# A change to a kernel

A Trainium2 kernel in raw Bass. Each change is traced through the code before it is run; then its result is given, and at the end why.

## The inputs

The reference program's inputs, by name, type and shape:

~~~text
x: float32 [32, 64, 256]
ctx_1024: float32 [32, 64, 128]
fside_BxSx2_0: float32 [32, 64, 2]
L0_xattn_Wq: float32 [256, 256]
L0_xattn_Wkv: float32 [128, 512]
L0_xattn_Wout: float32 [256, 256]
L0_xattn_bout: float32 [256]
L0_ffn_W1: float32 [1024, 256]
L0_ffn_b1: float32 [1024]
L0_ffn_W2: float32 [256, 1024]
L0_ffn_b2: float32 [256]
L0_ffn_s_act1: float32 [1]
L0_ffn_s_act2: float32 [1]
~~~

## The kernel

This version passes the check below. Parts that the changes do not touch are left out, as marked.

~~~python
import numpy as np
BATCH, SEQ, DIM, CTX = 32, 64, 256, 128
HEADS = 32
HD = DIM // HEADS
FFN = 1024
TOK = BATCH * SEQ
P = 128
TILES = TOK // P
GROUPS = 4
HG = HEADS // GROUPS
WIDE = 512
WT = WIDE // P
NWIDE = TOK // WIDE
CHUNK = 256
NCHUNK = TOK // CHUNK
KD = DIM // P
FT = FFN // P
# ... lines 18 to 20 left out
def _build(nc, t):
    import concourse.bass as bass
    from concourse import mybir
    f32, f16, bf16 = mybir.dt.float32, mybir.dt.float16, mybir.dt.bfloat16
    ALU = mybir.AluOpType
    ACT = mybir.ActivationFunctionType
    AX = mybir.AxisListType
    ReduceOp = bass.bass_isa.ReduceOp
    EPS = 1e-5
    ROUND = 1.5 * 2.0 ** 23
    SMIN, SMAX = -8.0, 7.0
    UMAX = 15.0
    QOFF = 128.0
    I32 = 2.0 ** 31
# ... lines 35 to 38 left out
    SM_SCALE = float(1.0 / np.sqrt(HD).astype(np.float32))
    def sb(name, shape, dt=f32):
        return nc.alloc_sbuf_tensor(name, shape, dt)
    def sem(name):
        return nc.alloc_semaphore(name)
    proj_or_probs = sb("proj_or_probs", [P, KD * TOK])
    trig_or_ffn = sb("trig_or_ffn", [P, 2 * TOK])
    prod_or_out = sb("prod_or_out", [P, 4 * WIDE])
# ... lines 47 to 51 left out
    x_sb = sb("x_sb", [P, TILES, DIM])
    ctxT = ctx_or_p32[:, :]
    pos_sb = sb("pos_sb", [P, TILES, 2])
# ... lines 55 to 67 stand in the diff
    b1 = sb("b1", [P, FT])
    b2 = sb("b2", [1, DIM])
    s12 = sb("s12", [P, 2])
# ... lines 71 to 76 left out
    bnst = sb("bnst", [P, TILES, 6])
    mv = sb("mv", [P, TILES, 2])
    ve = sb("ve", [P, TILES])
    rstd = sb("rstd", [P, TILES])
    nmr = sb("nmr", [P, TILES])
    mhalf = sb("mhalf", [P, TILES])
# ... lines 83 to 89 left out
    qk = sb("qk", [P, 2, 2 * GROUPS, HG, CHUNK], f16)
# ... lines 91 to 98 left out
    p_hi, p_lo = (proj_or_probs[:, i * TOK:(i + 1) * TOK].bitcast(f16).rearrange("p (b n) -> p b n", b=2)
                  for i in range(2))
    vmov = xln_or_v[:, :].bitcast(f16).rearrange("p (b u n) -> p b u n", b=2, u=2)
# ... lines 102 to 113 stand in the diff
    SW, ISW, C12, IC12, IS12, UA = (sc[:, 2 * i:2 * i + 2] for i in range(6))
    b1i = sb("b1i", [P, FT])
    b1u = sb("b1u", [P, FT])
    b2i = proj_w_or_b[0:1, 0:DIM]
    neg128 = sb("neg128", [P, 1], bf16)
    r2 = proj_w_or_b[0:1, DIM:2 * DIM]
    r2p = proj_w_or_b[0:1, 512:896].bitcast(bf16).rearrange("p (i n) -> p i n", i=3)
    r2rows = proj_w_or_b[0:3, 896:1024].bitcast(bf16)
    ones3 = sb("ones3", [3, P], bf16)
    qk_scr = nc.dram_tensor("qk_scr", [2 * GROUPS, HG, 16, TOK], f16).ap()
    ksw_scr = nc.dram_tensor("ksw_scr", [GROUPS, P, TOK], f16).ap()
    ps = nc.alloc_psum_tensor("ps", [P, 8, 512], f32)
    ld_ctx0 = sem("ld_ctx0")
    ld_pos, ld_ctx, ld_x0, ld_x, ld_wv, ld_wqk, ld_misc, ld_wf = (
# ... lines 128 to 130 left out
    bn_ok, ag_ok = sem("bn_ok"), sem("ag_ok")
    rs_ok, xqa_ok, xqb_ok = sem("rs_ok"), sem("xqa_ok"), sem("xqb_ok")
    trig_arg, trig_ok, trigT_ps, trigT_sb, tab_ps, tab_sb = (
        sem(n) for n in ("trig_arg", "trig_ok", "trigT_ps", "trigT_sb", "tab_ps", "tab_sb"))
    v_ps, vhi_ok, vlo_ok = sem("v_ps"), sem("vhi_ok"), sem("vlo_ok")
    consts_ok = sem("consts_ok")
    var_ok, rstd_ok, nmr_ok, xln_ok, xT_ps, xT_sb = (
        sem(n) for n in ("var_ok", "rstd_ok", "nmr_ok", "xln_ok", "xT_ps", "xT_sb"))
    proj_ps = [sem("q_ps"), sem("k_ps")]
    prod_half, rot_half = sem("prod_half"), sem("rot_half")
    hi_ok = [sem("qhi_ok"), sem("khi_ok")]
    lo_ok = [sem("qlo_ok"), sem("klo_ok")]
    scr_ok = sem("scr_ok")
    zeros_ok = sem("zeros_ok")
    ld_chunk = [sem("ld_chunk0"), sem("ld_chunk1")]
    s_ps, s_red = sem("s_ps"), sem("s_red")
    m_ps, m_sb, m_row = sem("m_ps"), sem("m_sb"), sem("m_row")
    st_ps, exp_ok, plo_dve, plo_pool = sem("st_ps"), sem("exp_ok"), sem("plo_dve"), sem("plo_pool")
    vm_ok = sem("vm_ok")
# ... lines 150 to 162 stand in the diff
    LD_MISC = 16 * 6
# ... lines 164 to 169 stand in the diff
        return None if isinstance(it, int) and it == 0 else (it - 1, j - lag + 4)
    with nc.Block() as block:
        @block.sync
        def _(sp):
            sp.dma_start(pos_sb[:, :, :], t["pos"].rearrange("(n p) c -> p n c", p=P)).then_inc(ld_pos, 16)
            sp.dma_start(x_sb[:, 0:WT, :], x_tiles[:, 0:WT, :]).then_inc(ld_x0, 16)
            sp.dma_start(ctxT[:, 0:WIDE], t["ctxT"][:, 0:WIDE]).then_inc(ld_ctx0, 16)
            sp.dma_start(x_sb[:, WT:TILES, :], x_tiles[:, WT:TILES, :]).then_inc(ld_x, 16)
# ... lines 178 to 183 stand in the diff
            sp.dma_start(b2[:, :], t["b2"].rearrange("(a n) -> a n", a=1)).then_inc(ld_misc, 16)
            for i in range(2):
                sp.dma_start(s12[:, i:i + 1], t[f"s{i + 1}"].rearrange("(a n) -> a n", a=1).to_broadcast([P, 1])
                             ).then_inc(ld_misc, 16)
            def store_scratch(n):
                tok = slice(n * WIDE, (n + 1) * WIDE)
                for w in (1, 0):
                    sp.wait_ge(hi_ok[w], n + 1)
                    sp.wait_ge(lo_ok[w], n + 1)
# ... lines 193 to 199 left out
            def load_chunk(tok0, b):
# ... lines 201 to 206 left out
                sp.dma_start(qst[:, b, :, :], q_rows[:, :, tk]).then_inc(s, 16)
                sp.dma_start(kst[:, b, :, :], k_rows[:, :, tk]).then_inc(s, 16)
                sp.dma_start(ksw[:, b, :, :], ksw_scr.rearrange("g r t -> r g t")[:, :, tk]).then_inc(s, 16)
            store_scratch(0)
            sp.wait_ge(zeros_ok, 4)
            load_chunk(0, 0)
            for n in range(1, NWIDE):
                store_scratch(n)
# ... lines 215 to 222 stand in the diff
            def loads(it, last):
                left1, left0, mx0, mx2 = (sp.snap(sp.to_reg(v)) if not isinstance(it, int) else v for v in
                                          (GROUPS * 4 * it, GROUPS * (4 * it + 2), 4 * it + 1, 4 * it + 3))
                if not (isinstance(it, int) and it == 0):
                    sp.wait_ge(st_ps, left1)
# ... lines 228 to 240 left out
            sp.wait_ge(r2_ok, 3)
            for i in range(3):
# ... lines 243 to 261 stand in the diff
                        pool.wait_ge(prod_half, 4 * n + 2 * o + h + 1)
                        nc.gpsimd.tensor_tensor(rot[w][:, h * WIDE:(h + 1) * WIDE], prod[:, 2 * h, :],
                                                prod[:, 2 * h + 1, :], op).then_inc(rot_half, 1)
# ... lines 265 to 274 stand in the diff
            pool.wait_ge(xT_ps, KD * NWIDE)
            pool.memset(xln_or_v[:, :], 0.0).then_inc(dch2, 1)
            rotate(3)
            pool.wait_ge(dch2, 1)
            pool.wait_ge(lo_ok[0], NWIDE)
# ... lines 280 to 290 left out
            def v_copy(it, j):
# ... lines 292 to 295 left out
                for b in range(2):
                    for part, v in ((0, v_hi), (1, v_lo)):
# ... lines 298 to 301 left out
                        last = nc.gpsimd.tensor_copy(dst, src)
                last.then_inc(vm_ok, 1)
            def low_part(it, ph):
                for g in (1, 3):
                    pool.wait_ge(exp_ok, GROUPS * (4 * it + ph) + g + 1)
                    cols = slice(512 * g, 512 * g + 512)
                    nc.gpsimd.tensor_tensor(p_lo[:, ph % 2, cols], p32[:, g, :], p_hi[:, ph % 2, cols],
                                            ALU.subtract).then_inc(plo_pool, 1)
            def step(it, j):
# ... lines 311 to 336 stand in the diff
                act.wait_ge(v_ps, r + 1)
                nc.scalar.activation(v_hi[:, r * WT:(r + 1) * WT, :].rearrange("p n d -> p (n d)"),
                                     ps[:, 6:8, :].rearrange("p b n -> p (b n)"), ACT.Copy).then_inc(vhi_ok, 1)
            def xT_copy(n):
                for k in range(KD):
                    act.wait_ge(xT_ps, KD * n + k + 1)
                    nc.scalar.activation(xT[:, k, ds(n * WIDE, WIDE)], ps[:, k, :], ACT.Copy).then_inc(xT_sb, 1)
            def norm1(n):
                if isinstance(n, int) and n < 2:
                    act.wait_ge(nmr_ok, n + 1)
                if not (isinstance(n, int) and n == 0):
                    act.wait_ge(xT_ps, KD * n)
                for i in range(WT):
                    ins = nc.scalar.activation(
                        xln[:, i, :], x_sb[:, ds(n * WT + i, 1), :].rearrange("p o d -> p (o d)"), ACT.Identity,
                        scale=rstd[:, ds(n * WT + i, 1)], bias=nmr[:, ds(n * WT + i, 1)])
                ins.then_inc(xln_ok, 1)
            def high_part(n):
                for w in (1, 0):
                    act.wait_ge(rot_half, 4 * n + 4 - 2 * w)
                    if not (isinstance(n, int) and n == 0):
                        act.wait_ge(scr_ok, STORES * n)
# ... lines 359 to 385 stand in the diff
                    act.wait_ge(st_ps, GROUPS * p + g + 1)
                    if not (isinstance(it, int) and p < 1):
                        act.wait_ge((plo_dve, plo_pool)[g % 2], 2 * p - 1 + g // 2)
# ... lines 389 to 392 left out
                    nc.scalar.activation(p_hi[:, ph % 2, 512 * g:512 * g + 512], src, ACT.Exp,
                                         scale=SM_SCALE).then_inc(exp_ok, 1)
# ... lines 395 to 410 left out
            def step(it, j):
                l, m, tail = lagged(it, j, 1), lagged(it, j, 3), isinstance(it, int) and it == TAIL
                if l:
                    exps(*l, (0, 1, 2))
                if m:
                    oT_copy(*m, tail)
                if not tail:
# ... lines 418 to 423 stand in the diff
                for j in range(4):
                    step(it, j)
            for j in range(3):
# ... lines 427 to 449 stand in the diff
            chain = [0]
            def link(ins):
                chain[0] += 1
                ins.then_inc(dch, 1)
                dve.wait_ge(dch, chain[0])
# ... lines 455 to 461 left out
            link(V.tensor_scalar(k8[:, :], k8[:, :], ROUND, None, ALU.subtract))
            link(V.scalar_tensor_tensor(out=y8[:, :], in0=k8[:, :], scalar=-TWO_PI_HI, in1=y8[:, :],
                                        op0=ALU.mult, op1=ALU.add))
# ... lines 465 to 478 stand in the diff
                                       op0=ALU.add, op1=ALU.add).then_inc(ag_ok, 1)
                dve.wait_ge(ag_ok, 2 * part + 1)
                V.tensor_tensor(m[:, :, 1], m[:, :, 1], m[:, :, 1], ALU.mult)
                V.tensor_scalar(m[:, :, 0], m[:, :, 0], 0.5, None, ALU.mult)
                V.tensor_scalar(v, v, 1.0 / DIM, None, ALU.mult).then_inc(ag_ok, 1)
                dve.wait_ge(ag_ok, 2 * part + 2)
                V.scalar_tensor_tensor(out=v, in0=m[:, :, 1], scalar=0.25, in1=v,
                                       op0=ALU.mult, op1=ALU.add).then_inc(done, 1)
            def mean_over_deviation(part, first, last):
                dve.wait_ge(rstd_ok, part + 1)
                V.scalar_tensor_tensor(out=nmr[:, first:last], in0=mv[:, first:last, 0], scalar=-1.0,
                                       in1=rstd[:, first:last], op0=ALU.mult, op1=ALU.mult).then_inc(nmr_ok, 1)
            def v_low(r):
                dve.wait_ge(vhi_ok, r + 1)
                V.tensor_tensor(v_lo[:, r * WT:(r + 1) * WT, :].rearrange("p n d -> p (n d)"),
                                ps[:, 6:8, :].rearrange("p b n -> p (b n)"),
                                v_hi[:, r * WT:(r + 1) * WT, :].rearrange("p n d -> p (n d)"),
                                ALU.subtract).then_inc(vlo_ok, 1)
            def k_low(n):
# ... lines 498 to 503 stand in the diff
                    for h in range(2):
                        if not (isinstance(n, int) and n == 0 and o == 0):
                            dve.wait_ge(rot_half, 4 * n + 2 * o + h - 1)
                        for eo, trg in ((0, h), (1, 1 - h)):
                            ins = V.tensor_tensor(prod[:, 2 * h + eo, :], ps[:, 2 + 2 * w + eo, :],
# ... lines 509 to 515 stand in the diff
            link(V.tensor_tensor(tr, tr, trig3[:, :, 0:8], ALU.subtract))
            link(V.tensor_copy(trig3[:, :, 8:16], tr))
            link(V.tensor_tensor(tr, tr, trig3[:, :, 8:16], ALU.subtract))
            V.tensor_copy(trig3[:, :, 16:24], tr).then_inc(trig_ok, 1)
            mean_over_deviation(0, 0, WT)
            dve.wait_ge(ld_id, 32)
# ... lines 522 to 536 stand in the diff
                    dve.wait_ge(s_ps, GROUPS * p + g + 1)
                    V.tensor_reduce(nmax[:, ph % 2, HG * g:HG * g + HG],
                                    ps[:, g % 2, :].rearrange("p (h k) -> p h k", k=SEQ), AX.X, ALU.max,
                                    negate=True).then_inc(s_red, 1)
            def low_part(it, ph, g):
                dve.wait_ge(exp_ok, GROUPS * (4 * it + ph) + g + 1)
                cols = slice(512 * g, 512 * g + 512)
                V.tensor_tensor(p_lo[:, ph % 2, cols], p32[:, g, :], p_hi[:, ph % 2, cols],
                                ALU.subtract).then_inc(plo_dve, 1)
            def normalise(it, ph):
# ... lines 547 to 556 left out
                for e in range(2):
                    for q in range(2):
# ... lines 559 to 561 left out
                        ins = V.tensor_tensor(
                            on[64 * e:64 * e + 64, q, :, :].rearrange("p (b h) d -> p b h d", b=2),
                            av[:, :, :, 0:HD], rd.unsqueeze(3).to_broadcast([64, 2, HP // 2, HD]), ALU.mult)
                ins.then_inc(on_ok, 1)
            def residual(it, ph):
                p = 4 * it + ph
                dve.wait_ge(wo_ps, p + 1)
                if isinstance(it, int) and p == 0:
# ... lines 570 to 605 stand in the diff
                    normalise(*m)
                if (a := lagged(it, j, 2)):
                    low_part(*a, 2)
                if not tail:
                    reduces(it, j, (0, 1))
                if (l := lagged(it, j, 4)):
# ... lines 612 to 624 stand in the diff
                for j in range(4):
# ... lines 626 to 678 stand in the diff
            def v_round(r):
                if r:
                    pe.wait_ge(vhi_ok, r)
                    pe.wait_ge(vlo_ok, r)
                for i in range(WT):
                    tl = r * WT + i
# ... lines 685 to 695 left out
            def project(n):
                for w in (1, 0):
                    if not (isinstance(n, int) and n == 0):
                        pe.wait_ge(prod_half, 4 * n - 2 * w)
                    if w == 0:
                        pe.wait_ge(xT_sb, KD * (n + 1))
                    for eo in range(2):
                        out = ps[:, 2 + 2 * w + eo, :]
                        if w:
                            ins = T.matmul(out, wk[:, eo * P:(eo + 1) * P], ctxT[:, ds(n * WIDE, WIDE)],
                                           start=True, stop=True)
                        else:
                            for k in range(KD):
                                ins = T.matmul(out, wq[:, k, eo * P:(eo + 1) * P], xT[:, k, ds(n * WIDE, WIDE)],
                                               start=(k == 0), stop=(k == KD - 1))
                    ins.then_inc(proj_ps[w], 1)
# ... lines 712 to 718 stand in the diff
            ins.then_inc(trigT_ps, 1)
            pe.wait_ge(ld_ctx0, 16)
# ... lines 721 to 723 left out
            for i in range(8):
# ... lines 725 to 729 left out
                T.matmul(ps[:, 2 + i % 6, :], sel16[:, (i // 4) * P:(i // 4 + 1) * P],
                         trigT[:, (i % 4) * WIDE:(i % 4 + 1) * WIDE], start=True, stop=True).then_inc(tab_ps, 1)
            pe.wait_ge(ld_wqk, 32)
# ... lines 733 to 740 stand in the diff
                p, b = 4 * it + ph, ph // 2
                if gs[0] == 0:
# ... lines 743 to 807 left out
            def step(it, j):
                tail = isinstance(it, int) and it == TAIL
                l, a, o, w = (lagged(it, j, lag) for lag in (1, 2, 3, 4))
                if not tail:
                    max_logits(it, j, (0, 1))
                if w:
                    out_project(*w)
                if a:
                    attend(*a, 0)
                if not tail:
                    max_logits(it, j, (2, 3))
                if l:
                    pe.wait_ge(m_row, 16 * (4 * l[0] + l[1] + 1))
                    logits(*l, (0, 1))
                if a:
                    attend(*a, 1)
                if l:
                    logits(*l, (2,))
                if o:
                    o_transposes(*o, TILES if tail else 4 * it + j)
                if not tail:
                    max_transpose(it, j)
                if l:
                    logits(*l, (3,))
            for j in range(4):
                step(0, j)
# ... lines 834 to 849 stand in the diff
                        c = k * WIDE + i * P
# ... lines 851 to 888 stand in the diff
    from concourse.bass_utils import run_bass_kernel_spmd as _run
    a = {k: np.asarray(v) for k, v in inputs.items()}
# ... lines 891 to 924 left out
~~~

## The check

Each version is built for the chip and then run in the instruction-level simulator with its race detector on. The run must end, and the outputs must be finite and agree with the reference within bounds. A version can fail by a data race, a semaphore race, a deadlock, NaN or inf, wrong values, a read of memory that it has not written, or a refusal by the build. The simulator fills memory that was never written with NaN and refuses most reads of bytes that still belong to an earlier tile.

## Change 1, to the kernel above

~~~diff
--- before.py
+++ after.py
@@ -55,13 +55,15 @@
     ident = sb("ident", [P, P])
     ident16 = sb("ident16", [P, P], bf16)
     sel = prod_or_out[0:24, 0:2 * P]
-    hl_buf = [sb(f"hl_{n}", [P, 4 * WIDE], f16) for n in "qk"]
+    hl_or_h = sb("hl_or_h", [P, 8 * WIDE], f16)
+    hl_buf = [hl_or_h[:, i * 4 * WIDE:(i + 1) * 4 * WIDE] for i in range(2)]
     sel16 = hl_buf[0][0:24, 0:2 * P].bitcast(bf16)
     wq = proj_w_or_b[:, 0:2 * DIM].rearrange("p (k n) -> p k n", k=KD)
     wk = proj_w_or_b[:, 2 * DIM:3 * DIM]
     wv = proj_w_or_b[:, 3 * DIM:4 * DIM]
     wo = sb("wo", [P, 2, DIM])
-    w1f, w2f = (trig_or_ffn[:, i * 4 * WIDE:(i + 1) * 4 * WIDE] for i in range(2))
+    w1f = trig_or_ffn[:, 0:4 * WIDE]
+    w2f = sb("w2f", [P, 4 * WIDE])
     w1q, w2q = (rot_or_w[:, i * 2 * WIDE:(i + 1) * 2 * WIDE].bitcast(bf16).rearrange("p (k n) -> p k n", k=k)
                 for i, k in ((0, KD), (1, FT)))
     bout_b = sb("bout_b", [P, DIM])
@@ -102,12 +104,13 @@
     rden = sb("rden", [P, 2 * HP])
     on = trigT_or_o[:, 0:DIM].rearrange("p (s h d) -> p s h d", h=HP, s=2)
     oT = trigT_or_o[:, DIM:2 * DIM].rearrange("p (e s q) -> p e s q", s=2, e=2)
-    rs = sb("rs", [P, WT])
-    hq = trig_or_ffn[:, 0:TOK].bitcast(bf16).rearrange("p (f t) -> p f t", f=FT)
+    rs = sb("rs", [P, TILES])
+    rnd = sb("rnd", [P, 2])
+    hq = [b.bitcast(bf16).rearrange("p (f t) -> p f t", f=FT) for b in (trig_or_ffn[:, 0:TOK], hl_or_h[:, :])]
     xq = trig_or_ffn[:, TOK:TOK + WT * DIM].rearrange("p (n d) -> p n d", n=WT)
     xq16 = trig_or_ffn[:, 3072:3584].bitcast(bf16).rearrange("p (n d) -> p n d", n=WT)
     xqT = trig_or_ffn[:, 3584:4096].bitcast(bf16).rearrange("p (k t) -> p k t", k=KD)
-    outt = prod_or_out[:, 0:WT * DIM].rearrange("p (n d) -> p n d", n=WT)
+    outt = prod_or_out[:, :].rearrange("p (b n d) -> p b n d", b=2, n=WT)
     wmax = sb("wmax", [P, 2])
     wmaxa = sb("wmaxa", [P, 2])
     sc = sb("sc", [P, 16])
@@ -150,13 +153,14 @@
     av_ps, on_ok, rd_ok = sem("av_ps"), sem("on_ok"), sem("rd_ok")
     ot_ps, ot_sb = sem("ot_ps"), sem("ot_sb")
     wo_ps, xb_ok, x1_ok = sem("wo_ps"), sem("xb_ok"), sem("x1_ok")
-    wm_ok, wma_ok, isw_ok, wr_ok, wq_ok, bu_ok = (
-        sem(n) for n in ("wm_ok", "wma_ok", "isw_ok", "wr_ok", "wq_ok", "bu_ok"))
+    wm_ok, wma_ok, isw_ok, wr_ok, wu_ok, wq_ok, bu_ok = (
+        sem(n) for n in ("wm_ok", "wma_ok", "isw_ok", "wr_ok", "wu_ok", "wq_ok", "bu_ok"))
+    ld_w2, st_ok = sem("ld_w2"), sem("st_ok")
     r2_ps, r2_ok, r2_ld = sem("r2_ps"), sem("r2_ok"), sem("r2_ld")
     var2_ok, rstd2_ok, xq_ok, xqT_ps, xqT_sb = (
         sem(n) for n in ("var2_ok", "rstd2_ok", "xq_ok", "xqT_ps", "xqT_sb"))
-    h_ps, h_sb, h_ok, y_ps, y_ok, out_ok = (
-        sem(n) for n in ("h_ps", "h_sb", "h_ok", "y_ps", "y_ok", "out_ok"))
+    h_ps, h_sb, h_ok, y_ps, y_ok = (sem(n) for n in ("h_ps", "h_sb", "h_ok", "y_ps", "y_ok"))
+    out_ok = [sem("out0_ok"), sem("out1_ok")]
     x_tiles = t["x"].rearrange("(n p) d -> p n d", p=P)
     out_tiles = t["out"].rearrange("(n p) d -> p n d", p=P)
     ds = bass.ds
@@ -164,6 +168,7 @@
     STORES = 16 * 4
     LOADS = 16 * (HG + 3)
     TAIL = TILES // 4
+    PARTS2 = ((0, TILES - WT), (TILES - WT, TILES))
     def lagged(it, j, lag):
         if j >= lag:
             return None if isinstance(it, int) and it == TAIL else (it, j - lag)
@@ -178,6 +183,8 @@
             sp.dma_start(ctxT[:, WIDE:TOK], t["ctxT"][:, WIDE:TOK]).then_inc(ld_ctx, 16)
             sp.dma_start(wq[:, :, :], t["wq"].rearrange("(k p) n -> p k n", p=P)).then_inc(ld_wqk, 16)
             sp.dma_start(wk[:, :], t["wk"]).then_inc(ld_wqk, 16)
+            sp.dma_start(w2f.rearrange("p (k n) -> p k n", k=FT),
+                         t["w2"].rearrange("(k p) n -> p k n", p=P)).then_inc(ld_w2, 16)
             sp.dma_start(bout_b[:, :], t["bout"].rearrange("(a n) -> a n", a=1).to_broadcast([P, DIM])).then_inc(ld_misc, 16)
             sp.dma_start(wo[:, :, :], t["wo"].rearrange("e p n -> p e n")).then_inc(ld_misc, 16)
             sp.dma_start(b1[:, :], t["b1"]).then_inc(ld_misc, 16)
@@ -215,8 +222,6 @@
             sp.wait_ge(prod_half, 4 * NWIDE)
             sp.dma_start(w1f.rearrange("p (k n) -> p k n", k=KD),
                          t["w1"].rearrange("(k p) n -> p k n", p=P)).then_inc(ld_wf, 16)
-            sp.dma_start(w2f.rearrange("p (k n) -> p k n", k=FT),
-                         t["w2"].rearrange("(k p) n -> p k n", p=P)).then_inc(ld_wf, 16)
             def max_row(it, j, copied=None):
                 sp.wait_ge(m_sb, 4 * it + j + 1 if copied is None else copied)
                 sp.dma_start(mgrp[0:P:32, j % 2, :, :], mrow[:, j % 2, :]).then_inc(m_row, 16)
@@ -243,19 +248,28 @@
                 sp.dma_start(r2rows[i:i + 1, :], r2p[0:1, i, :]).then_inc(r2_ld, 16)
             for n in range(NWIDE):
                 sp.wait_ge(y_ok, 2 * (n + 1))
-                sp.dma_start(out_tiles[:, ds(n * WT, WT), :], outt[:, :, :]).then_inc(out_ok, 16)
-                sp.wait_ge(out_ok, 16 * (n + 1))
+                sp.dma_start(out_tiles[:, n * WT:(n + 1) * WT, :], outt[:, n % 2, :, :]).then_inc(out_ok[n % 2], 16)
+            for o in out_ok:
+                sp.wait_ge(o, 16 * NWIDE // 2)
         @block.gpsimd
         def _(pool):
             pool.memset(mhalf[:, :], -0.5).then_inc(consts_ok, 1)
             pool.memset(neg128[:, :], -QOFF).then_inc(consts_ok, 1)
             pool.memset(ones3[:, :], 1.0).then_inc(consts_ok, 1)
+            pool.memset(rnd[:, 0:1], ROUND).then_inc(consts_ok, 1)
+            pool.memset(rnd[:, 1:2], -ROUND).then_inc(consts_ok, 1)
             pool.memset(ones[:, :], 1.0).then_inc(zeros_ok, 1)
             pool.memset(qk[:, 0, 0:GROUPS, :, :].bitcast(f32), 0.0).then_inc(zeros_ok, 1)
             def rstd1(part, first, last):
                 pool.wait_ge(var_ok, part + 1)
                 nc.gpsimd.tensor_tensor(rstd[:, first:last], ve[:, first:last], mhalf[:, first:last],
                                         ALU.pow).then_inc(rstd_ok, 1)
+            def max_of_weights(i, count):
+                pool.wait_ge(wm_ok, count)
+                pool.wait_ge(zeros_ok, 3)
+                nc.gpsimd.partition_all_reduce(wmaxa[:, i:i + 1], wmax[:, i:i + 1], P, ReduceOp.absmax
+                                               ).then_inc(wma_ok, 1)
+                pool.wait_ge(wma_ok, count)
             def rotate(n):
                 for o, w in enumerate((1, 0)):
                     for h, op in enumerate((ALU.subtract, ALU.add)):
@@ -265,10 +279,11 @@
                 pool.wait_ge(hi_ok[0], n + 1)
                 nc.gpsimd.tensor_tensor(hl[0][:, :, 1, :], rot[0].rearrange("p (e t) -> p e t", e=2),
                                         hl[0][:, :, 0, :], ALU.subtract).then_inc(lo_ok[0], 1)
-            pool.wait_ge(consts_ok, 3)
+            pool.wait_ge(consts_ok, 5)
             rstd1(0, 0, WT)
             pool.memset(qk[:, 0, GROUPS:, :, :].bitcast(f32), 0.0).then_inc(zeros_ok, 1)
             rstd1(1, WT, TILES)
+            max_of_weights(1, 1)
             pool.memset(qk[:, 1, :, :, :].bitcast(f32), 0.0).then_inc(zeros_ok, 1)
             for n in range(NWIDE - 1):
                 rotate(n)
@@ -311,26 +326,27 @@
                 if (l := lagged(it, j, 1)):
                     v_copy(*l)
                     pool.wait_ge(vm_ok, 4 * l[0] + l[1] + 1)
-                if isinstance(it, int) and it == 0 and j == 0:
-                    pool.wait_ge(wm_ok, 2)
-                    nc.gpsimd.partition_all_reduce(wmaxa[:, :], wmax[:, :], P, ReduceOp.absmax).then_inc(wma_ok, 1)
-                    pool.wait_ge(wma_ok, 1)
                 if l:
                     low_part(*l)
+                if isinstance(it, int) and it == 0 and j == 1:
+                    pool.wait_ge(plo_pool, 2)
+                    max_of_weights(0, 2)
             for j in range(4):
                 step(0, j)
             with pool.Fori(1, 4) as it:
                 for j in range(4):
                     step(it, j)
             step(TAIL, 0)
-            with pool.Fori(0, NWIDE) as n:
-                pool.wait_ge(var2_ok, n + 1)
-                nc.gpsimd.tensor_tensor(rstd[:, ds(n * WT, WT)], ve[:, ds(n * WT, WT)], mhalf[:, 0:WT], ALU.pow).then_inc(rstd2_ok, 1)
+            for part, (first, last) in enumerate(PARTS2):
+                pool.wait_ge(var2_ok, part + 1)
+                nc.gpsimd.tensor_tensor(rstd[:, first:last], ve[:, first:last], mhalf[:, first:last],
+                                        ALU.pow).then_inc(rstd2_ok, 1)
         @block.scalar
         def _(act):
             act.dma_start(ident[:, :], t["ident"]).then_inc(ld_id, 16)
             act.dma_start(sel[:, :], t["sel"]).then_inc(ld_id, 16)
             act.dma_start(wv[:, :], t["wv"]).then_inc(ld_wv, 16)
+            act.wait_ge(consts_ok, 5)
             act.wait_ge(trig_arg, 1)
             nc.scalar.activation(trig[:, :], y8[:, :], ACT.Sin).then_inc(trig_ok, 1)
             def v_high(r):
@@ -359,27 +375,32 @@
                     nc.scalar.activation(hl[w][:, :, 0, :], rot[w].rearrange("p (e t) -> p e t", e=2),
                                          ACT.Copy).then_inc(hi_ok[w], 1)
             norm1(0)
-            v_high(0)
+            xT_copy(0)
             act.wait_ge(trigT_ps, 1)
             nc.scalar.activation(trigT[:, :], ps[0:24, 2:4, :].bitcast(bf16).rearrange("p b n -> p (b n)"),
                                  ACT.Copy).then_inc(trigT_sb, 1)
-            xT_copy(0)
-            norm1(1)
+            v_high(0)
             for i in range(8):
                 act.wait_ge(tab_ps, i + 1)
                 nc.scalar.activation(cs[:, i // 4, (i % 4) * WIDE:(i % 4 + 1) * WIDE], ps[:, 2 + i % 6, :],
                                      ACT.Copy).then_inc(tab_sb, 1)
-            xT_copy(1)
-            norm1(2)
-            high_part(0)
-            for n in range(2, NWIDE):
+            norm1(1)
+            for n in range(1, NWIDE):
                 xT_copy(n)
                 if n + 1 < NWIDE:
                     norm1(n + 1)
-                v_high(n - 1)
+                v_high(n)
                 high_part(n - 1)
-            v_high(NWIDE - 1)
             high_part(NWIDE - 1)
+            def scale_and_round(i):
+                wf, q = ((w1f, w1q), (w2f[:, :], w2q))[i]
+                act.wait_ge(isw_ok, 2 - i)
+                nc.scalar.activation(wf, wf, ACT.Identity, scale=ISW[:, i:i + 1], bias=rnd[:, 0:1]).then_inc(wr_ok, 1)
+                act.wait_ge(wr_ok, 2 - i)
+                for w in range(2):
+                    act.wait_ge(lo_ok[w], NWIDE)
+                nc.scalar.activation(q.rearrange("p k n -> p (k n)"), wf, ACT.Identity,
+                                     bias=rnd[:, 1:2]).then_inc(wu_ok, 1)
             def exps(it, ph, gs):
                 p = 4 * it + ph
                 for g in gs:
@@ -418,6 +439,8 @@
                     max_copy(it, j)
                 if l:
                     exps(*l, (3,))
+                if isinstance(it, int) and it == 0 and j in (0, 3):
+                    scale_and_round((1, None, None, 0)[j])
             for j in range(4):
                 step(0, j)
             with act.Fori(1, TAIL) as it:
@@ -427,23 +450,23 @@
                 step(TAIL, j)
             def xqT_copy(n):
                 act.wait_ge(xqT_ps, n + 1)
+                if n:
+                    act.wait_ge(h_ps, FT * n)
                 nc.scalar.activation(xqT[:, :, :].rearrange("p k t -> p (k t)"), ps[:, 0, :].bitcast(bf16),
                                      ACT.Copy).then_inc(xqT_sb, 1)
             def hidden(n):
                 for f in range(FT):
                     act.wait_ge(h_ps, FT * n + f + 1)
-                    if f == 0 and not (isinstance(n, int) and n == 0):
-                        act.wait_ge(y_ps, 2 * n)
-                    nc.scalar.activation(hq[:, f, :], ps[:, 1 + f % 4, :], ACT.Identity, scale=UA[:, 0:1],
+                    if f == 0 and n > 1:
+                        act.wait_ge(y_ps, 2 * (n - 1))
+                    nc.scalar.activation(hq[n % 2][:, f, :], ps[:, 1 + f % 4, :], ACT.Identity, scale=UA[:, 0:1],
                                          bias=b1u[:, f:f + 1]).then_inc(h_sb, 1)
             act.wait_ge(bu_ok, 1)
             xqT_copy(0)
-            hidden(0)
-            xqT_copy(1)
-            with act.Fori(1, NWIDE - 1) as n:
+            for n in range(NWIDE):
                 hidden(n)
-                xqT_copy(n + 1)
-            hidden(NWIDE - 1)
+                if n + 1 < NWIDE:
+                    xqT_copy(n + 1)
         @block.vector
         def _(dve):
             V = nc.vector
@@ -465,14 +488,12 @@
             link(V.scalar_tensor_tensor(out=y8[:, :], in0=k8[:, :], scalar=-TWO_PI_LO, in1=y8[:, :],
                                         op0=ALU.mult, op1=ALU.add))
             V.tensor_scalar(y8[:, :], y8[:, :], PI_IN, -PI_IN, ALU.min, ALU.max).then_inc(trig_arg, 1)
-            def stats(part, first, count, done):
-                tiles = slice(first, first + count) if isinstance(first, int) else ds(first, count)
-                for i in range(count):
-                    ins = V.bn_stats(bnst[:, ds(first + i, 1), :].rearrange("p o s -> p (o s)"),
-                                     x_sb[:, ds(first + i, 1), :].rearrange("p o d -> p (o d)"))
-                ins.then_inc(bn_ok, 1)
-                dve.wait_ge(bn_ok, part + 1)
-                b, m, v = bnst[:, tiles, :], mv[:, tiles, :], ve[:, tiles]
+            def row_stats(tile):
+                V.bn_stats(bnst[:, ds(tile, 1), :].rearrange("p o s -> p (o s)"),
+                           x_sb[:, ds(tile, 1), :].rearrange("p o d -> p (o d)")).then_inc(bn_ok, 1)
+            def variance(part, first, last, rows, done):
+                dve.wait_ge(bn_ok, rows)
+                b, m, v = bnst[:, first:last, :], mv[:, first:last, :], ve[:, first:last]
                 V.tensor_tensor(m[:, :, 1], b[:, :, 1], b[:, :, 4], ALU.subtract)
                 V.tensor_tensor(m[:, :, 0], b[:, :, 1], b[:, :, 4], ALU.add)
                 V.scalar_tensor_tensor(out=v, in0=b[:, :, 2], scalar=EPS * DIM, in1=b[:, :, 5],
@@ -498,6 +519,31 @@
                 dve.wait_ge(hi_ok[1], n + 1)
                 V.tensor_tensor(hl[1][:, :, 1, :], rot[1].rearrange("p (e t) -> p e t", e=2),
                                 hl[1][:, :, 0, :], ALU.subtract).then_inc(lo_ok[1], 1)
+            def weight_max(i):
+                dve.wait_ge((ld_wf, ld_w2)[i], 16)
+                V.tensor_reduce(wmax[:, i:i + 1], (w1f, w2f[:, :])[i], AX.X, ALU.max,
+                                apply_absolute_value=True).then_inc(wm_ok, 1)
+            def weight_scale(i):
+                dve.wait_ge(wma_ok, 2 - i)
+                link(V.tensor_scalar(SW[:, i:i + 1], wmaxa[:, i:i + 1], 1.0 / SMAX, None, ALU.mult))
+                V.reciprocal(ISW[:, i:i + 1], SW[:, i:i + 1]).then_inc(isw_ok, 1)
+            def biases():
+                dve.wait_ge(ld_misc, LD_MISC)
+                V.reciprocal(IS12, s12[:, :])
+                link(V.tensor_tensor(C12, s12[:, :], SW, ALU.mult))
+                link(V.reciprocal(IC12, C12))
+                V.tensor_tensor(UA[:, 0:1], C12[:, 0:1], IS12[:, 1:2], ALU.mult)
+                V.tensor_scalar(b1i[:, :], b1[:, :], IC12[:, 0:1], -I32, ALU.mult, ALU.max)
+                link(V.tensor_scalar(b2i[:, :], b2[:, :], IC12[0:1, 1:2], -I32, ALU.mult, ALU.max))
+                V.tensor_scalar(b1i[:, :], b1i[:, :], I32, ROUND, ALU.min, ALU.add)
+                link(V.tensor_scalar(b2i[:, :], b2i[:, :], I32, ROUND, ALU.min, ALU.add))
+                V.tensor_scalar(b1i[:, :], b1i[:, :], ROUND, UA[:, 0:1], ALU.subtract, ALU.mult)
+                link(V.tensor_scalar(b2i[:, :], b2i[:, :], ROUND, None, ALU.subtract))
+                V.tensor_scalar(b1u[:, :], b1i[:, :], QOFF, None, ALU.add).then_inc(bu_ok, 1)
+            def weight_clip(i):
+                dve.wait_ge(wu_ok, 2 - i)
+                q = (w1q, w2q)[i].rearrange("p k n -> p (k n)")
+                V.tensor_scalar(q, q, SMIN, SMAX, ALU.max, ALU.min).then_inc(wq_ok, 1)
             def products(n):
                 for o, w in enumerate((1, 0)):
                     dve.wait_ge(proj_ps[w], n + 1)
@@ -509,7 +555,9 @@
                                                   cs[:, trg, ds(n * WIDE, WIDE)], ALU.mult)
                         ins.then_inc(prod_half, 1)
             dve.wait_ge(ld_x0, 16)
-            stats(0, 0, WT, var_ok)
+            for i in range(WT):
+                row_stats(i)
+            variance(0, 0, WT, WT, var_ok)
             tr = trig[:, :].rearrange("p (n j) -> p n j", j=8)
             dve.wait_ge(trig_ok, 1)
             link(V.tensor_copy(trig3[:, :, 0:8], tr))
@@ -522,15 +570,20 @@
             V.tensor_copy(sel16[:, :], sel[:, :]).then_inc(consts_ok, 1)
             V.tensor_copy(ident16[:, :], ident[:, :]).then_inc(consts_ok, 1)
             dve.wait_ge(ld_x, 16)
-            stats(1, WT, TILES - WT, var_ok)
+            with dve.Fori(WT, TILES) as i:
+                row_stats(i)
+            variance(1, WT, TILES, TILES, var_ok)
             v_low(0)
             mean_over_deviation(1, WT, TILES)
+            weight_max(1)
             dve.wait_ge(tab_sb, 8)
             for n in range(NWIDE):
                 products(n)
                 k_low(n)
-                if n:
-                    v_low(n)
+                if n == 0:
+                    weight_scale(1)
+                if n + 1 < NWIDE:
+                    v_low(n + 1)
             def reduces(it, ph, gs):
                 p = 4 * it + ph
                 for g in gs:
@@ -570,36 +623,6 @@
                     dve.wait_ge(xb_ok, 1)
                 xt = x_sb[:, ds(p, 1), :].rearrange("p o d -> p (o d)")
                 V.tensor_tensor(xt, ps[:, 7, 0:DIM], xt, ALU.add).then_inc(x1_ok, 1)
-            def weight_max():
-                dve.wait_ge(ld_wf, 32)
-                for i, w in enumerate((w1f, w2f)):
-                    V.tensor_reduce(wmax[:, i:i + 1], w[:, :], AX.X, ALU.max,
-                                    apply_absolute_value=True).then_inc(wm_ok, 1)
-            def weight_quant():
-                dve.wait_ge(wma_ok, 1)
-                for w in range(2):
-                    dve.wait_ge(lo_ok[w], NWIDE)
-                dve.wait_ge(ld_misc, LD_MISC)
-                link(V.tensor_scalar(SW, wmaxa[:, :], 1.0 / SMAX, None, ALU.mult))
-                V.reciprocal(IS12, s12[:, :])
-                V.tensor_tensor(C12, s12[:, :], SW, ALU.mult)
-                link(V.reciprocal(ISW, SW))
-                link(V.reciprocal(IC12, C12))
-                link(V.tensor_tensor(UA[:, 0:1], C12[:, 0:1], IS12[:, 1:2], ALU.mult))
-                V.tensor_scalar(w1f[:, :], w1f[:, :], ISW[:, 0:1], ROUND, ALU.mult, ALU.add)
-                link(V.tensor_scalar(w2f[:, :], w2f[:, :], ISW[:, 1:2], ROUND, ALU.mult, ALU.add))
-                q1, q2 = (q[:, :, :].rearrange("p k n -> p (k n)") for q in (w1q, w2q))
-                V.tensor_scalar(q1, w1f[:, :], ROUND, SMAX, ALU.subtract, ALU.min)
-                link(V.tensor_scalar(q2, w2f[:, :], ROUND, SMAX, ALU.subtract, ALU.min))
-                V.tensor_scalar(q1, q1, SMIN, None, ALU.max)
-                V.tensor_scalar(q2, q2, SMIN, None, ALU.max).then_inc(wq_ok, 1)
-                V.tensor_scalar(b1i[:, :], b1[:, :], IC12[:, 0:1], -I32, ALU.mult, ALU.max)
-                link(V.tensor_scalar(b2i[:, :], b2[:, :], IC12[0:1, 1:2], -I32, ALU.mult, ALU.max))
-                V.tensor_scalar(b1i[:, :], b1i[:, :], I32, ROUND, ALU.min, ALU.add)
-                link(V.tensor_scalar(b2i[:, :], b2i[:, :], I32, ROUND, ALU.min, ALU.add))
-                V.tensor_scalar(b1i[:, :], b1i[:, :], ROUND, UA[:, 0:1], ALU.subtract, ALU.mult)
-                link(V.tensor_scalar(b2i[:, :], b2i[:, :], ROUND, None, ALU.subtract))
-                V.tensor_scalar(b1u[:, :], b1i[:, :], QOFF, None, ALU.add).then_inc(bu_ok, 1)
             def step(it, j):
                 tail = isinstance(it, int) and it == TAIL
                 if (m := lagged(it, j, 3)):
@@ -612,13 +635,68 @@
                     residual(*l)
                 if not tail:
                     reduces(it, j, (2, 3))
-                if isinstance(it, int) and it == 0:
-                    if j == 0:
-                        weight_max()
-                    if j == 1:
-                        weight_quant()
+                if isinstance(it, int) and it == 0 and j in (1, 2, 3):
+                    (None, lambda: weight_max(0), lambda: weight_scale(0), biases)[j]()
                 if (l := lagged(it, j, 1)):
                     low_part(*l, 0)
+                if (m := lagged(it, j, 4)):
+                    dve.wait_ge(x1_ok, 4 * m[0] + m[1] + 1)
+                    row_stats(4 * m[0] + m[1])
+                if isinstance(it, int) and it == TAIL:
+                    after_tail_step(j)
+            def norm2_factors(part):
+                first, last = PARTS2[part]
+                dve.wait_ge(rstd2_ok, part + 1)
+                V.tensor_scalar(rs[:, first:last], rstd[:, first:last], IS12[:, 0:1], None, ALU.mult).then_inc(rs_ok, 1)
+            def norm2(n):
+                dve.wait_ge(rs_ok, 1 if n < NWIDE - 1 else 2)
+                for i in range(WT):
+                    tl = n * WT + i
+                    ins = V.tensor_scalar(xq[:, i, :], x_sb[:, tl, :], mv[:, tl, 0:1], rs[:, tl:tl + 1],
+                                          ALU.subtract, ALU.mult)
+                ins.then_inc(xqa_ok, 1)
+                if n:
+                    dve.wait_ge(xqT_ps, n)
+                dve.wait_ge(xqa_ok, n + 1)
+                V.tensor_scalar(xq16[:, :, :], xq[:, :, :], ROUND, ROUND, ALU.add, ALU.subtract).then_inc(xqb_ok, 1)
+                dve.wait_ge(xqb_ok, n + 1)
+                V.tensor_scalar(xq16[:, :, :], xq16[:, :, :], SMIN, SMAX, ALU.max, ALU.min).then_inc(xq_ok, 1)
+            def clip_hidden(n, fs):
+                for f in fs:
+                    dve.wait_ge(h_sb, FT * n + f + 2)
+                    h = hq[n % 2][:, f:f + 2, :]
+                    V.tensor_scalar(h, h, QOFF, QOFF + UMAX, ALU.max, ALU.min).then_inc(h_ok, 1)
+            def finish(n, b):
+                dve.wait_ge(y_ps, 2 * n + b + 1)
+                if b == 0 and n > 1:
+                    dve.wait_ge(out_ok[n % 2], 16 * (n // 2))
+                V.scalar_tensor_tensor(
+                    out=outt[:, n % 2, 2 * b:2 * b + 2, :].rearrange("p n d -> p (n d)"),
+                    in0=ps[:, 5 + b, :], scalar=C12[:, 1:2],
+                    in1=x_sb[:, n * WT + 2 * b:n * WT + 2 * b + 2, :].rearrange("p n d -> p (n d)"),
+                    op0=ALU.mult, op1=ALU.add).then_inc(y_ok, 1)
+            def constant_row():
+                dve.wait_ge(r2_ps, 1)
+                link(V.tensor_tensor(r2[:, :], ps[0:1, 7, 0:DIM], b2i[:, :], ALU.add))
+                for i in range(3):
+                    V.tensor_copy(r2p[:, i, :], r2[:, :]).then_inc(r2_ok, 1)
+                    dve.wait_ge(r2_ok, i + 1)
+                    if i < 2:
+                        link(V.tensor_tensor(r2[:, :], r2[:, :], r2p[:, i, :], ALU.subtract))
+            def after_tail_step(j):
+                if j == 0:
+                    weight_clip(1)
+                    weight_clip(0)
+                    variance(2, *PARTS2[0], TILES + PARTS2[0][1], var2_ok)
+                if j == 1:
+                    norm2_factors(0)
+                    norm2(0)
+                if j == 2:
+                    norm2(1)
+                if j == 3:
+                    variance(3, *PARTS2[1], 2 * TILES, var2_ok)
+                    constant_row()
+                    norm2_factors(1)
             for j in range(4):
                 step(0, j)
             with dve.Fori(1, TAIL) as it:
@@ -626,53 +704,14 @@
                     step(it, j)
             for j in range(4):
                 step(TAIL, j)
-            def norm2(n):
-                stats(n + 2, n * WT, WT, var2_ok)
-                dve.wait_ge(rstd2_ok, n + 1)
-                V.tensor_scalar(rs[:, :], rstd[:, ds(n * WT, WT)], IS12[:, 0:1], None, ALU.mult).then_inc(rs_ok, 1)
-                dve.wait_ge(rs_ok, n + 1)
-                for i in range(WT):
-                    V.tensor_scalar(xq[:, i, :], x_sb[:, ds(n * WT + i, 1), :].rearrange("p o d -> p (o d)"),
-                                    mv[:, ds(n * WT + i, 1), 0], rs[:, i:i + 1], ALU.subtract, ALU.mult).then_inc(xqa_ok, 1)
-                dve.wait_ge(xqa_ok, WT * (n + 1))
-                V.tensor_scalar(xq[:, :, :], xq[:, :, :], SMIN, SMAX, ALU.max, ALU.min).then_inc(xqb_ok, 1)
-                dve.wait_ge(xqb_ok, n + 1)
-                if not (isinstance(n, int) and n == 0):
-                    dve.wait_ge(xqT_ps, n)
-                V.tensor_scalar(xq16[:, :, :], xq[:, :, :], ROUND, ROUND, ALU.add, ALU.subtract).then_inc(xq_ok, 1)
-            def clip_hidden(n):
-                for f in range(0, FT, 2):
-                    dve.wait_ge(h_sb, FT * n + f + 2)
-                    h = hq[:, f:f + 2, :]
-                    V.tensor_scalar(h, h, QOFF, QOFF + UMAX, ALU.max, ALU.min).then_inc(h_ok, 1)
-            def finish(n):
+            clip_hidden(0, range(0, FT, 2))
+            for n in range(NWIDE):
+                if n + 2 < NWIDE:
+                    norm2(n + 2)
                 for b in range(2):
-                    dve.wait_ge(y_ps, 2 * n + b + 1)
-                    if b == 0 and not (isinstance(n, int) and n == 0):
-                        dve.wait_ge(out_ok, 16 * n)
-                    V.scalar_tensor_tensor(
-                        out=outt[:, 2 * b:2 * b + 2, :].rearrange("p n d -> p (n d)"),
-                        in0=ps[:, 5 + b, :], scalar=C12[:, 1:2],
-                        in1=x_sb[:, ds(n * WT + 2 * b, 2), :].rearrange("p n d -> p (n d)"),
-                        op0=ALU.mult, op1=ALU.add).then_inc(y_ok, 1)
-            dve.wait_ge(r2_ps, 1)
-            link(V.tensor_tensor(r2[:, :], ps[0:1, 5, 0:DIM], b2i[:, :], ALU.add))
-            for i in range(3):
-                ins = V.tensor_copy(r2p[:, i, :], r2[:, :])
-                ins.then_inc(r2_ok, 1)
-                dve.wait_ge(r2_ok, i + 1)
-                if i < 2:
-                    link(V.tensor_tensor(r2[:, :], r2[:, :], r2p[:, i, :], ALU.subtract))
-            norm2(0)
-            norm2(1)
-            clip_hidden(0)
-            finish(0)
-            with dve.Fori(1, NWIDE - 1) as n:
-                norm2(n + 1)
-                clip_hidden(n)
-                finish(n)
-            clip_hidden(NWIDE - 1)
-            finish(NWIDE - 1)
+                    if n + 1 < NWIDE:
+                        clip_hidden(n + 1, range(4 * b, 4 * b + 4, 2))
+                    finish(n, b)
         @block.tensor
         def _(pe):
             T = nc.tensor
@@ -712,7 +751,7 @@
             pe.wait_ge(ld_id, 32)
             x_transposes(0)
             pe.wait_ge(trig_ok, 2)
-            pe.wait_ge(consts_ok, 5)
+            pe.wait_ge(consts_ok, 7)
             for i in range(TILES):
                 ins = T.transpose(ps[0:24, 2 + i // 8, :].bitcast(bf16)[:, (i % 8) * P:(i % 8 + 1) * P],
                                   trig3[:, i, :], ident16[:, :])
@@ -733,8 +772,8 @@
             pe.wait_ge(ld_ctx, 16)
             pe.wait_ge(tab_sb, 8)
             for n in range(1, NWIDE):
+                project(n - 1)
                 x_transposes(n)
-                project(n - 1)
                 v_round(n)
             project(NWIDE - 1)
             def max_logits(it, ph, gs):
@@ -834,16 +873,15 @@
             with pe.Fori(1, TAIL) as it:
                 for j in range(4):
                     step(it, j)
-            for j in range(4):
-                step(TAIL, j)
-            pe.wait_ge(wq_ok, 1)
-            pe.wait_ge(on_ok, TILES)
-            for f in range(FT):
-                ins = T.matmul(ps[0:1, 5, 0:DIM], neg128[:, :], w2q[:, f, :], start=(f == 0), stop=(f == FT - 1))
-            ins.then_inc(r2_ps, 1)
+            def constant_row():
+                pe.wait_ge(wq_ok, 1)
+                pe.wait_ge(x1_ok, TILES)
+                for f in range(FT):
+                    ins = T.matmul(ps[0:1, 7, 0:DIM], neg128[:, :], w2q[:, f, :], start=(f == 0), stop=(f == FT - 1))
+                ins.then_inc(r2_ps, 1)
             def xq_transposes(n):
                 pe.wait_ge(xq_ok, n + 1)
-                if not (isinstance(n, int) and n == 0):
+                if n:
                     pe.wait_ge(xqT_sb, n)
                 for k in range(KD):
                     for i in range(WT):
@@ -851,38 +889,44 @@
                         ins = T.transpose(ps[:, 0, :].bitcast(bf16)[:, c:c + P], xq16[:, i, k * P:(k + 1) * P],
                                           ident16[:, :])
                 ins.then_inc(xqT_ps, 1)
-            def ffn1(n):
-                pe.wait_ge(xqT_sb, n + 1)
+            def ffn1(n, f):
+                if f == 0:
+                    pe.wait_ge(xqT_sb, n + 1)
+                if n or f > 3:
+                    pe.wait_ge(h_sb, FT * n + f - 3)
+                for k in range(KD):
+                    ins = T.matmul(ps[:, 1 + f % 4, :], w1q[:, k, f * P:(f + 1) * P], xqT[:, k, :],
+                                   start=(k == 0), stop=(k == KD - 1))
+                ins.then_inc(h_ps, 1)
+            def ffn2(n, i):
+                if i == 0:
+                    pe.wait_ge(h_ok, FT // 2 * (n + 1))
+                if i % 2 == 0 and n:
+                    pe.wait_ge(y_ok, 2 * n - 1 + i // 2)
+                out = ps[:, 5 + i // 2, (i % 2) * DIM:(i % 2 + 1) * DIM]
                 for f in range(FT):
-                    if not (isinstance(n, int) and FT * n + f < 4):
-                        pe.wait_ge(h_sb, FT * n + f - 3)
-                    for k in range(KD):
-                        ins = T.matmul(ps[:, 1 + f % 4, :], w1q[:, k, f * P:(f + 1) * P], xqT[:, k, :],
-                                       start=(k == 0), stop=(k == KD - 1))
-                    ins.then_inc(h_ps, 1)
-            def ffn2(n):
-                pe.wait_ge(h_ok, FT // 2 * (n + 1))
-                for i in range(WT):
-                    if i % 2 == 0 and not (isinstance(n, int) and n == 0):
-                        pe.wait_ge(y_ok, 2 * n - 1 + i // 2)
-                    out = ps[:, 5 + i // 2, (i % 2) * DIM:(i % 2 + 1) * DIM]
-                    for f in range(FT):
-                        T.matmul(out, hq[:, f, i * P:(i + 1) * P], w2q[:, f, :], start=(f == 0), stop=False)
-                    ins = T.matmul(out, ones3[:, :], r2rows[:, :], start=False, stop=True)
-                    if i % 2:
-                        ins.then_inc(y_ps, 1)
-            xq_transposes(0)
-            pe.wait_ge(r2_ok, 1)
-            ffn1(0)
+                    T.matmul(out, hq[n % 2][:, f, i * P:(i + 1) * P], w2q[:, f, :], start=(f == 0), stop=False)
+                ins = T.matmul(out, ones3[:, :], r2rows[:, :], start=False, stop=True)
+                if i % 2:
+                    ins.then_inc(y_ps, 1)
+            for j in range(4):
+                step(TAIL, j)
+                if j == 2:
+                    xq_transposes(0)
+            constant_row()
+            pe.wait_ge(wq_ok, 2)
+            for f in range(FT):
+                ffn1(0, f)
             xq_transposes(1)
             pe.wait_ge(r2_ld, 48)
-            ffn2(0)
-            with pe.Fori(1, NWIDE - 1) as n:
-                ffn1(n)
-                xq_transposes(n + 1)
-                ffn2(n)
-            ffn1(NWIDE - 1)
-            ffn2(NWIDE - 1)
+            for n in range(NWIDE):
+                for f in range(FT):
+                    if n + 1 < NWIDE:
+                        ffn1(n + 1, f)
+                    if f % 2:
+                        ffn2(n, f // 2)
+                if n + 2 < NWIDE:
+                    xq_transposes(n + 2)
 def kernel(**inputs):
     import concourse.bacc as _bacc
     from concourse import mybir as _mybir
~~~

### Trace

1. Diff, hunk by hunk.
- Buffers: `hl_buf` becomes two slices of `hl_or_h`. `w2f` leaves `trig_or_ffn` for its own 8 KiB. `rs` widens, `rnd` is new, `hq` becomes two buffers and `outt` two halves.
- Semaphores: `wu_ok`, `ld_w2`, `st_ok` and a pair `out_ok`; `PARTS2 = ((0,12),(12,16))`.
- SP: `w2f` loads early, `ld_wf` falls to 16, output stores alternate halves.
- Pool: two `rnd` memsets (`consts_ok` 5), `max_of_weights`, second rstd in two parts.
- ACT: front end reordered; `scale_and_round`; `xqT_copy` and `hidden` waits changed.
- DVE: `row_stats`/`variance`, split weight work, `v_low(n + 1)`, second norm pulled into the tail, `finish` with two halves.
- PE: `project(n-1)` before `x_transposes(n)`, constant row in bank 7, FFN1 and FFN2 interleaved.

2. Overlays. `hl_or_h` is 4096 f16, 8 KiB, and `hq[1]` views it as 8 x 512 bf16, which fits. `hq[0]` covers f32 columns 0:2048, the same as `w1f`; `xq` 2048:3072, `xq16` 3072:3584 and `xqT` 3584:4096 are disjoint. Does `hidden(0)` destroy `w1f` too early? Its last reader is ACT's own second activation in `scale_and_round(0)`, followed by `wu_ok`, the DVE clips and the rest of the chain to `h_ps`. That closes it. `outt` is 2 x 4 x 256 = 2048 columns, all of `prod_or_out`. The old `hl` contents are consumed by the scratch stores long before `hidden(1)`; attention inputs are loaded from that scratch.

3. `consts_ok`. Pool gives five, DVE two (`sel16`, `ident16`), and PE waits 7. Could DVE's increments stand in for Pool's at ACT's `wait_ge(consts_ok, 5)`? DVE first passes `mean_over_deviation(0, ...)`, needing `rstd_ok` 1, which Pool produces after its own wait for 5. So all five precede DVE's two, and `rnd` is written before ACT reads it.

4. Front end. ACT now runs `xT_copy(0)`, trigT copy, `v_high(0)`, eight table copies. PE issues `x_transposes(0)` and the trig transposes first, so the first two copies have producers. The v round's position and the table loop's waits are in left-out lines; the table matmuls use banks 2 to 7, and ACT still copies v before any table. DVE's `v_low(0)` also stands before its `tab_sb` wait.

5. Steady trips. PE n=1: `project(0)`, `x_transposes(1)`, `v_round(1)` waiting `vhi_ok`, `vlo_ok` 1. ACT n=1: `xT_copy(1)`, `norm1(2)`, `v_high(1)`, `high_part(0)`. DVE n=0: `products(0)`, `k_low(0)` needing `hi_ok[1]` 1, then `v_low(1)`. Is there a ring? `high_part(0)` needs v round 1, which needs only `v_low(0)`, already done. Middle trip: `v_round(2)` needs `vlo_ok` 2, given before `products(1)`. Last: `v_round(3)` needs `vlo_ok` 3 from DVE n=1, whose `v_low(2)` needs `vhi_ok` 3 from ACT n=2. No cycle. `project(n)` still waits `prod_half` 4n-2 and 4n before overwriting banks 4,5 and 2,3.

6. Weight scaling. `weight_max(1)` waits `ld_w2` 16 and gives `wm_ok` 1; Pool reduces column 1, `wma_ok` 1. Could that reduce meet the unfinished `rstd1(1)`? `wm_ok` follows `mean_over_deviation(1)`, which waited `rstd_ok` 2. `weight_scale(1)` gives `isw_ok` 1 for ACT at j=0. At j=1 DVE gives `wm_ok` 2; Pool first waits `plo_pool` 2, which needs the phase-0 exponentials at ACT j=1, independent of DVE's j=2. Then `wma_ok` 2, `isw_ok` 2, ACT at j=3. No ring. `q` overwrites `rot_or_w` only after both `lo_ok` reach 4. Adding then subtracting ROUND through the bias leaves integers exact in bf16; SMIN/SMAX follow in `weight_clip`. The Trainium skill's ScalarE page gives scale and bias as a fused multiply-add, so only a last-bit tie can differ.

7. `biases`. The unlinked IS12 and UA writes are each followed by a linked DVE instruction before their readers; the skill's PSUM page calls the VectorE queue strict FIFO. `bu_ok` stands on the final b1u. The six `ld_misc` loads still total `LD_MISC`.

8. Second norm. `bn_ok` is 4, then 16 after the Fori, then one per tile after `x1_ok`. At TAIL j=0 tile 12 has been counted, 29, so the wait for 28 covers tiles 0..11. At j=3 it is 32. `ag_ok` advances two per part, for 5,6 and 7,8. `rs_ok` 1 covers norm2 of 0,1,2, and 2 covers norm2(3).

9. Tail deadlock and bank 0. `norm2(1)` in DVE tail 2 waits `xqT_ps` 1, issued by PE after `step(TAIL, 2)`. That PE step does `out_project(3,2)` and `o_transposes(3,3)`; DVE's `normalise(3,3)` and `residual(3,2)` stand ahead of `norm2(1)`. PE also needs `xq_ok` 1 from DVE tail 1, which needs Pool part 0 after its TAIL step, needing the (3,3) exponentials, whose `plo_dve` 30 comes from DVE tail 0. It moves. Is bank 0 free? Its printed users before this are ACT's `xT_copy` in the front end and the DVE reduces of the scores, both before `xq_ok`. Bodies of other attention steps are left out.

10. Constant row. PE waits `wq_ok` 1, and `weight_clip(1)` is issued first, so w2q is ready. `x1_ok` 16 frees bank 7, and DVE's residual precedes its own `r2_ps` wait. `ffn2` waits `r2_ld` 48.

11. FFN loop. `ffn1(1,0)` reuses bank 1 after `h_sb` 5, matching hidden f=4. `xqT_copy(1)` waits `h_ps` 8. `ffn2(0,0)` needs `h_ok` 4 from `clip_hidden(0)`, before `norm2(2)`, which needs `xqT_ps` 2, already issued ahead of the loop. `finish(0,0)` needs `y_ps` 1 at f=3, after clips needing only ffn1(1,0..3). Middle trip: `hidden(2)` waits `y_ps` 2, so ffn2(0) has left `hq[0]`; `ffn2(1,0)` waits `y_ok` 1 and `ffn2(1,2)` waits 2. Last: `hidden(3)` waits `y_ps` 4. Each accumulation group in banks 5 and 6 is issued contiguously, so a later start clears only a finished group.

12. Output. n=2 and n=3 wait 16 on their own half; the end waits 32 on each, two stores apiece. `xq16` is rounded before the clip; large values are clipped afterwards, so bf16 loss there is harmless.

13. Weighing. No printed line leaves an access unordered, a count short or a ring closed. The riskiest new access is `xq_transposes(0)` into bank 0 before the tail ends, closed by `pe.wait_ge(xq_ok, n + 1)` behind DVE's reduces. Remaining doubt lies in left-out attention lines and the 8 KiB of growth. The forecast is a pass.

Verdict before the run: it passes the check (chance of passing: 77 in 100).

### Result

The version passed the check.

## Why change 1 passed

A near version failed with a semaphore race:

~~~text
SemaphoreRace: DVE (I-1725) waits for semaphore $185 out_ok >= 16, which can be met by SP (I-307) (incremented it to 16) and also by SP (I-309) (incremented it to 32): on hardware the wait may pass after either.
~~~

From that version to this one:

~~~diff
--- before.py
+++ after.py
@@ -160,6 +160,6 @@
     var2_ok, rstd2_ok, xq_ok, xqT_ps, xqT_sb = (
         sem(n) for n in ("var2_ok", "rstd2_ok", "xq_ok", "xqT_ps", "xqT_sb"))
-    h_ps, h_sb, h_ok, y_ps, y_ok, out_ok = (
-        sem(n) for n in ("h_ps", "h_sb", "h_ok", "y_ps", "y_ok", "out_ok"))
+    h_ps, h_sb, h_ok, y_ps, y_ok = (sem(n) for n in ("h_ps", "h_sb", "h_ok", "y_ps", "y_ok"))
+    out_ok = [sem("out0_ok"), sem("out1_ok")]
     x_tiles = t["x"].rearrange("(n p) d -> p n d", p=P)
     out_tiles = t["out"].rearrange("(n p) d -> p n d", p=P)
@@ -249,6 +249,7 @@
             for n in range(NWIDE):
                 sp.wait_ge(y_ok, 2 * (n + 1))
-                sp.dma_start(out_tiles[:, n * WT:(n + 1) * WT, :], outt[:, n % 2, :, :]).then_inc(out_ok, 16)
-            sp.wait_ge(out_ok, 16 * NWIDE)
+                sp.dma_start(out_tiles[:, n * WT:(n + 1) * WT, :], outt[:, n % 2, :, :]).then_inc(out_ok[n % 2], 16)
+            for o in out_ok:
+                sp.wait_ge(o, 16 * NWIDE // 2)
         @block.gpsimd
         def _(pool):
@@ -669,5 +670,5 @@
                 dve.wait_ge(y_ps, 2 * n + b + 1)
                 if b == 0 and n > 1:
-                    dve.wait_ge(out_ok, 16 * (n - 1))
+                    dve.wait_ge(out_ok[n % 2], 16 * (n // 2))
                 V.scalar_tensor_tensor(
                     out=outt[:, n % 2, 2 * b:2 * b + 2, :].rearrange("p n d -> p (n d)"),
~~~

The easiest place to break is reuse of an `outt` half. `finish(2, 0)` overwrites half 0, which the store of n=0 reads.

In the near version both stores raised one `out_ok`, and DVE waited `16 * (n - 1)`, which is 16 at n=2. By then `finish(1)` had raised `y_ok` to 4, so the n=1 store could also be in flight. The message says this: the wait for `out_ok >= 16` can be met by I-307, which brought it to 16, and by I-309, which brought it to 32; likely these are the stores of n=0 and n=1.

Here `.then_inc(out_ok[n % 2], 16)` and `dve.wait_ge(out_ok[n % 2], 16 * (n // 2))` keep the halves apart. At n=2 only the n=0 store can have raised `out_ok[0]`: the n=2 store waits `y_ok` 6, which `finish(2)` supplies after this wait. At n=3 the n=3 store waits `y_ok` 8 likewise.

The deciding rule comes from the message. The Trainium skill's DMA page gives the hardware reason: two DMAs in flight on one semaphore can fill its count before the first has landed.

The trace in hindsight. The forecast was right. Step 12 came nearest: it counted 16 on the own half at n=2 and n=3, and 32 at the end, all correct on recount. It did not ask which stores could meet that wait, the race that the near version shows, nor name the `y_ok` gate that closes it. Step 13 called the bank 0 transpose the riskiest access instead. Steps 4 and 9 rested partly on left-out lines (the `v_round` and table waits, the attention bodies); the pass settles those doubts and the space doubt of step 13 for the build and simulator only.

To carry over. When a change double-buffers an output whose stores stay in flight together, list every DMA increment that can be pending at the reuse wait; each one on the awaited semaphore that the wait does not count must be ordered after that wait or after the increments that it counts, which a semaphore for each half achieves here.
